# A change to a kernel

A Trainium2 kernel in Tile for eight cores. Each change is traced through the code before it is run; then its result is given, and at the end why.

## The inputs

From the reference program:

~~~python
kernel_name = 'mk_early_fusion_d1_tok_img1024_r4_a8685e'
~~~

The reference program's inputs, by name, type and shape, before any split over the cores:

~~~text
x: bfloat16 [8, 256, 64, 2]
txt: bfloat16 [8, 512, 256]
L0_tok_log_dt: bfloat16 [256]
L0_tok_inv_A_real: bfloat16 [256, 64]
L0_tok_A_imag: bfloat16 [256, 64]
L0_tok_B_ri: bfloat16 [256, 64, 2]
L0_attn_Wq: bfloat16 [256, 1024]
L0_attn_Wk: bfloat16 [256, 256]
L0_attn_Wv: bfloat16 [256, 256]
L0_attn_Wo: bfloat16 [1024, 256]
L0_ffn_Wr: bfloat16 [256, 8]
L0_ffn_br: bfloat16 [8]
L0_ffn_W1: bfloat16 [8, 256, 512]
L0_ffn_b1: bfloat16 [8, 512]
L0_ffn_W2: bfloat16 [8, 512, 256]
L0_ffn_b2: bfloat16 [8, 256]
~~~

## The kernel

This version passes the check below.

~~~python
import numpy as np
import concourse.bass as bass
import concourse.tile as tile
from concourse import mybir
from concourse.libnrt import PhysicalAddress, logical_to_physical_core_id
from concourse.replica_groups import get_dma_mask_from_physical
F32 = mybir.dt.float32
I32 = mybir.dt.int32
F16 = mybir.dt.float16
BF16 = mybir.dt.bfloat16
ACT = mybir.ActivationFunctionType
ALU = mybir.AluOpType
GROUPS = [list(range(8))]
EPS = 1e-5
NTXT = 512
NTOK = 256
L = 768
def input_shard_spec():
    c = ("core_a", "core_b", "hbm")
    return {
        "x": (None, c, None, None),
        "txt": (c, None, None),
        "L0_tok_log_dt": (c,),
        "L0_tok_inv_A_real": (c, None),
        "L0_tok_A_imag": (c, None),
        "L0_tok_B_ri": (c, None, None),
    }
def rope_table():
    inv = 1.0 / 10000.0 ** (np.arange(0, 64, 2, dtype=np.float64) / 64)
    f = np.arange(L, dtype=np.float64)[None, :] * inv[:, None]
    cos, sin = np.cos(f), np.sin(f)
    c64 = np.concatenate([cos, cos], 0)
    s64 = np.concatenate([-sin, sin], 0)
    return np.stack([np.tile(c64, (2, 1)), np.tile(s64, (2, 1))], 1).astype(np.float16)
NS = 15
def routing_tables():
    tri = np.triu(np.ones((128, 128)), 1).astype(np.float16)
    rows = np.zeros((128, 92), np.float32)
    rows[:, 0:4] = 128.0 * np.arange(4)
    rows[:, 4:68] = np.tril(np.ones((8, 8)), -1).reshape(-1)
    rows[:, 68:84] = np.arange(16)
    rows[0:8, 84:92] = np.eye(8)
    return tri, rows
def kernel(tc, ins, outs):
    nc = tc.nc
    out = outs[0]
    PS = bass.MemoryType.PSUM
    pe, dve, act, pool = nc.tensor, nc.vector, nc.scalar, nc.gpsimd
    cs_d = nc.inline_tensor(rope_table(), name="rope_cs")
    tri, rows = routing_tables()
    tri_d = nc.inline_tensor(tri, name="tri")
    rows_d = nc.inline_tensor(rows, name="rows")
    code_d = nc.inline_tensor(np.tile(7 - np.arange(16, dtype=np.int32) % 8, (128, 1)), name="code")
    slots_in = nc.dram_tensor("slots_in", [NS * 128, 256], F16)
    slots_out = nc.dram_tensor("slots_out", [NS * 128, 256], F16)
    idb_d = nc.inline_tensor(np.eye(128, dtype=np.float32), name="ident_f32")
    with (
        tc.tile_pool(name="w", bufs=1) as wp,
        tc.tile_pool(name="wk", bufs=2) as wk,
        tc.tile_pool(name="pp", bufs=1) as pp,
        tc.tile_pool(name="sh", bufs=1) as sh_pool,
        tc.tile_pool(name="sh2", bufs=1) as sh2_pool,
        tc.tile_pool(name="ps_s", bufs=2, space=PS) as ps_s,
        tc.tile_pool(name="ps_o", bufs=2, space=PS) as ps_o,
        tc.tile_pool(name="ps_m", bufs=2, space=PS) as ps_m,
    ):
        act.preload_act_table_set("natural_log_exp_and_others")
        txt_sb = wp.tile([128, 4, 256], BF16, name="txt_sb")
        nc.sync.dma_start(txt_sb[:], ins["txt"][0].rearrange("(t p) d -> p t d", p=128))
        idf = wp.tile([128, 128], F32, name="idf")
        nc.scalar.dma_start(idf[:], idb_d[:])
        wqk = wp.tile([128, 2, 1280], BF16, name="wqk")
        nc.sync.dma_start(wqk[:, :, 1024:1280], ins["L0_attn_Wk"][:, :].rearrange("(k p) n -> p k n", p=128))
        wq_src = ins["L0_attn_Wq"][:, :].rearrange("(k p) (a s g d) -> p k a s g d", p=128, a=2, s=2, g=4)
        wq_dst = wqk[:, :, 0:1024].rearrange("p k (a g s d) -> p k a g s d", a=2, g=4, s=2)
        def load_wq(a):
            for s in range(2):
                for k in range(2):
                    nc.sync.dma_start(wq_dst[:, k, a, :, s, :], wq_src[:, k, a, s])
        load_wq(0)
        a32 = wp.tile([32, 2, 64], BF16, name="a32")
        b32 = wp.tile([32, 64, 2], BF16, name="b32")
        ldt = wp.tile([32, 1], BF16, name="ldt")
        nc.scalar.dma_start(ldt[:], ins["L0_tok_log_dt"][:].unsqueeze(1))
        nc.scalar.dma_start(a32[:, 0, :], ins["L0_tok_inv_A_real"][:, :])
        nc.sync.dma_start(a32[:, 1, :], ins["L0_tok_A_imag"][:, :])
        cs = wp.tile([128, 2, L], F16, name="cs")
        nc.sync.dma_start(cs[:], cs_d[:, :, :])
        nc.sync.dma_start(b32[:], ins["L0_tok_B_ri"][:, :, :])
        xs = wp.tile([128, 2, 64, 2], BF16, name="xs")
        nc.sync.dma_start(
            xs[:], ins["x"][:, :, :, :].rearrange("c h n r -> (c h) (n r)").rearrange("(t p) f -> p t f", p=128)
            .rearrange("p t (n r) -> p t n r", r=2)
        )
        wv = wp.tile([128, 2, 256], BF16, name="wv")
        nc.sync.dma_start(wv[:], ins["L0_attn_Wv"][:, :].rearrange("(k p) n -> p k n", p=128))
        load_wq(1)
        wo = wp.tile([128, 8, 256], BF16, name="wo")
        wr = wp.tile([128, 2, 8], BF16, name="wr")
        br = wp.tile([128, 8], BF16, name="br")
        b1r = wp.tile([32, 128], BF16, name="b1r")
        b2s = wp.tile([128, 256], BF16, name="b2s")
        b1s = wp.tile([128, 512], BF16, name="b1s")
        wcat = wp.tile([128, 8, 2048], BF16, name="wcat")
        w1 = wcat[:, :, 0:1024].rearrange("p e (k n) -> p e k n", k=2)
        w2 = wcat[:, :, 1024:2048].rearrange("p e (k n) -> p e k n", k=4)
        zero = wp.tile([128, 256], F16, name="zero")
        tri_sb = wp.tile([128, 128], F16, name="tri_sb")
        ones = wp.tile([128, 128], F16, name="ones16")
        rows_sb = wp.tile([128, 92], F32, name="rows_sb")
        code = wp.tile([128, 16], I32, name="code_sb")
        for m in (zero, b1s, b2s):
            pool.memset(m[:], 0.0)
        pool.memset(ones[:], 1.0)
        def late_loads():
            nc.sync.dma_start(wo[:], ins["L0_attn_Wo"][:, :].rearrange("(k p) n -> p k n", p=128))
            nc.sync.dma_start(wr[:], ins["L0_ffn_Wr"][:, :].rearrange("(k p) n -> p k n", p=128))
            nc.sync.dma_start(br[:], ins["L0_ffn_br"][:].partition_broadcast(128))
            nc.sync.dma_start(b1r[:], ins["L0_ffn_b1"][:, :].rearrange("e (f p) -> (e f) p", p=128))
            nc.sync.dma_start(b2s[0:8, :], ins["L0_ffn_b2"][:, :])
            nc.sync.dma_start(code[:], code_d[:, :])
        def load_experts():
            for name, k, c, n in [("L0_ffn_W1", i, 512 * i, 512) for i in range(2)] + [("L0_ffn_W2", i, 1024 + 256 * i, 256) for i in range(4)]:
                nc.sync.dma_start(wcat[:, :, c:c + n], ins[name][:, k * 128:(k + 1) * 128, :].rearrange("e p n -> p e n"))
        late_loads()
        load_experts()
        nc.sync.dma_start(b1s[0:8, :], ins["L0_ffn_b1"][:, :])
        nc.sync.dma_start(tri_sb[:], tri_d[:, :])
        nc.sync.dma_start(rows_sb[:], rows_d[:, :])
        nc.sync.dma_start(slots_in[:, :].rearrange("(t p) d -> p t d", p=128), zero[:].unsqueeze(1).to_broadcast([128, NS, 256]))
        idh = wp.tile([128, 128], F16, name="idh")
        dve.tensor_copy(idh[:], idf[:])
        idb = wp.tile([128, 128], BF16, name="idb")
        dve.tensor_copy(idb[:], idf[:])
        idf_ones = wp.tile([128, 1], F32, name="ones")
        dve.memset(idf_ones[:], 1.0)
        wsw = wp.tile([128, 2, 1280], BF16, name="wsw")
        def swap_columns(c0, n):
            for kt in range(2):
                src = wqk[:, kt, c0:c0 + n].rearrange("p (h s d) -> p h s d", s=2, d=32)
                dst = wsw[:, kt, c0:c0 + n].rearrange("p (h s d) -> p h s d", s=2, d=32)
                for s in range(2):
                    dve.tensor_copy(dst[:, :, s, :], src[:, :, 1 - s, :])
        eps = wp.tile([128, 1], F32, name="eps")
        dve.memset(eps[:], EPS)
        xnT = wp.tile([128, 2, L], F16, name="xnT")
        qT = wp.tile([128, 8, L], F16, name="qT")
        kT = wp.tile([128, 2, 2, L], F16, name="kT")
        pool.memset(kT[64:128, :, 0, :], 0.0)
        pool.memset(kT[0:64, :, 1, :], 0.0)
        vt = wp.tile([128, 6, 4, 65], F16, name="vt")
        dve.memset(vt[:, :, :, 64:65], 1.0)
        xtok = wp.tile([128, 2, 256], F32, name="xtok")
        def copy(eng, dst, src):
            if eng is act:
                act.activation(dst, src, ACT.Copy)
            else:
                eng.tensor_copy(dst, src)
        def resid(t):
            return xtok[:, t, :] if t < 2 else txt_sb[:, t - 2, :]
        def layer_norm(srcs, dst, tag):
            n = len(srcs)
            mv = wk.tile([128, n, 2], F32, name="mv" + tag, tag="mv" + tag)
            for i, s in enumerate(srcs):
                st = wk.tile([128, 6], F32, name="st" + tag, tag="st")
                dve.bn_stats(st[:], s)
                dve.bn_aggr(mv[:, i, :], st[:])
            r = wk.tile([128, n], F32, name="rs" + tag, tag="rs" + tag)
            act.activation(r[:], mv[:, :, 1], ACT.Ln, bias=eps[:])
            act.activation(r[:], r[:], ACT.Exp, scale=-0.5)
            nb = wk.tile([128, n], F32, name="nb" + tag, tag="nb" + tag)
            dve.scalar_tensor_tensor(nb[:], mv[:, :, 0], -1.0, r[:], op0=ALU.mult, op1=ALU.mult)
            for i, s in enumerate(srcs):
                if i % 2 == 0:
                    act.activation(dst[:, i, :], s, ACT.Identity, scale=r[:, i:i + 1], bias=nb[:, i:i + 1])
                else:
                    dve.tensor_scalar(dst[:, i, :], s, r[:, i:i + 1], nb[:, i:i + 1], op0=ALU.mult, op1=ALU.add)
        def transpose_x(xn, n, dstT, c0, eng):
            pt = ps_m.tile([128, 2, n, 128], F16, name="pt", tag="m")
            for i in range(n):
                for k in range(2):
                    pe.transpose(pt[:, k, i, :], xn[:, i, k * 128:(k + 1) * 128], idh[:])
            copy(eng, dstT[:, :, c0:c0 + 128 * n], pt[:].rearrange("p k a b -> p k (a b)"))
        def project(cols, dst, add_eng):
            n = cols[0][2]
            m = len(cols)
            c0 = cols[0][1]
            sh = [128, m, n]
            t = wk.tile([128, 2, m, n], F16, name="t_rope", tag="t_rope", bufs=3)
            for v, w in enumerate((wqk, wsw)):
                ps = ps_m.tile([128, m, n], F32, name="ps_q", tag="m")
                for i, (j, _, _) in enumerate(cols):
                    for k in range(2):
                        pe.matmul(ps[:, i, :], w[:, k, j * 128:(j + 1) * 128], xnT[:, k, c0:c0 + n],
                                  start=k == 0, stop=k == 1)
                dve.tensor_tensor(t[:, v], ps[:], cs[:, v:v + 1, c0:c0 + n].to_broadcast(sh), op=ALU.mult)
            if isinstance(dst, list):
                for s in range(2):
                    rows = slice(64 * s, 64 * s + 64)
                    add_eng.tensor_tensor(dst[s], t[rows, 0], t[rows, 1], op=ALU.add)
                return
            return add_eng.tensor_tensor(dst, t[:, 0], t[:, 1], op=ALU.add)
        def project_v(t, eng):
            ps = ps_m.tile([128, 256], F32, name="ps_v", tag="m")
            for k in range(2):
                pe.matmul(ps[:], xnT[:, k, t * 128:(t + 1) * 128], wv[:, k, :], start=k == 0, stop=k == 1)
            copy(eng, vt[:, t, :, 0:64], ps[:].rearrange("p (v d) -> p v d", v=4))
        def scores(j, kt, c0):
            p = pp.tile([128, 2, 2, 256], BF16, name="p", tag="p", bufs=10)
            ps = ps_s.tile([128, 2, 2, 256], F32, name="ps_s", tag="s")
            kp = j // 4
            for i in range(2):
                for s in range(2):
                    pe.matmul(ps[:, s, i, :], kT[:, kp, s, (kt + i) * 128:(kt + i + 1) * 128],
                              qT[:, j, c0:c0 + 256], start=True, stop=True)
            act.activation(p[:], ps[:], ACT.Exp, scale=0.125)
            return p
        rinv = wp.tile([128, 6, 16], F32, name="rinv")
        on = wp.tile([128, 6, 16, 64], F16, name="on")
        part = sh2_pool.tile([128, 2, 8, 2, 2, 65], F32, name="part", offset=0)
        def weigh(j, pt):
            kp = j // 4
            po = ps_o.tile([128, 2, 2, 65], F32, name="po", tag="o")
            n = len(pt) * 8
            i = 0
            for kt in pt:
                for d in range(2):
                    for s in range(2):
                        for q in range(2):
                            pe.matmul(po[:, s, q, :], pt[kt][:, s, d, q * 128:(q + 1) * 128], vt[:, kt + d, 2 * kp + s, :],
                                      start=i == 0, stop=i >= n - 4, skip_group_check=True)
                            i += 1
            return po
        def normalise(j, po, t0, eng):
            kp, g = divmod(j, 4)
            hv = rinv[:, t0:t0 + 2, 8 * kp:8 * kp + 8].rearrange("p t (s g) -> p s t g", g=4)[:, :, :, g]
            dve.reciprocal(hv, po[:, :, :, 64])
            ov = on[:, t0:t0 + 2, 8 * kp:8 * kp + 8, :].rearrange("p t (s g) d -> p s t g d", g=4)[:, :, :, g, :]
            eng.tensor_tensor(ov, po[:, :, :, 0:64], hv.unsqueeze(3).to_broadcast([128, 2, 2, 64]), op=ALU.mult)
        h2 = wp.tile([128, 6, 256], F32, name="h2")
        def out_proj(t):
            pt = ps_m.tile([128, 8, 128], F16, name="pt_o", tag="m")
            flat = on[:, t].rearrange("p h d -> p (h d)")
            for i in range(8):
                pe.transpose(pt[:, i, :], flat[:, i * 128:(i + 1) * 128], idh[:])
            oT = wk.tile([128, 8, 128], F16, name="oT", tag="oT")
            copy(act, oT[:], pt[:])
            ph = ps_m.tile([128, 256], F32, name="ps_h", tag="m")
            for i in range(8):
                pe.matmul(ph[:], oT[:, i, :], wo[:, i, :], start=i == 0, stop=i == 7)
            dve.tensor_tensor(h2[:, t, :], ph[:], resid(t), op=ALU.add)
        for h in range(2):
            xn_txt = wk.tile([128, 2, 256], F16, name="xn_txt", tag="xn")
            layer_norm([txt_sb[:, 2 * h + i, :] for i in range(2)], xn_txt, "a")
            transpose_x(xn_txt, 2, xnT, NTOK + 256 * h, dve)
        def project_k_txt(kp, eng):
            project([(8 + kp, NTOK, NTXT)], [kT[64 * s:64 * s + 64, kp:kp + 1, s, NTOK:L] for s in range(2)], eng)
        def project_q(j, c0, eng):
            return project([(j, c0, 256), (j + 1, c0, 256)], qT[:, j:j + 2, c0:c0 + 256], eng)
        swap_columns(1024, 256)
        project_k_txt(0, dve)
        swap_columns(0, 512)
        project_q(0, 256, dve)
        for t in range(2, 6):
            project_v(t, act)
        z = wk.tile([128, 2, 16], F32, name="z", bufs=1)
        s2 = wk.tile([128, 4, 16], F32, name="s2", bufs=1)
        Bs = wk.tile([128, 2, 1, 16], F32, name="Bs", bufs=1)
        C = wk.tile([128, 2, 8, 16], F16, name="C", bufs=1)
        E = wk.tile([128, 2, 4, 16], F32, name="E", bufs=1)
        BE = wk.tile([128, 2, 4, 16], F16, name="BE", bufs=1)
        W = sh_pool.tile([128, 2, 33, 16], F32, name="W", offset=0)
        T = sh_pool.tile([128, 2, 16, 16], F32, name="cT", offset=4224)
        U = sh_pool.tile([128, 2, 16, 16], F32, name="cU", offset=6272)
        snd = sh_pool.tile([128, 8, 2, 32], F32, name="snd", offset=4224)
        rcv = sh_pool.tile([128, 8, 2, 32], F32, name="rcv", offset=6272)
        Tp = sh_pool.tile([128, 2, 8, 16], F32, name="cTp", offset=20608)
        Up = sh_pool.tile([128, 2, 8, 16], F32, name="cUp", offset=21632)
        W16 = sh_pool.tile([128, 2, 16, 64], F16, name="W16", offset=8320)
        V16 = sh_pool.tile([128, 2, 33, 16], F16, name="V16", offset=22656)
        T16 = sh_pool.tile([128, 2, 32, 16], F16, name="T16", offset=12416)
        U16 = sh_pool.tile([128, 2, 32, 16], F16, name="U16", offset=14464)
        G16 = sh_pool.tile([128, 2, 4, 8, 16], F16, name="G16", offset=16512)
        def cmul(eng, dr, di, a, b, shape):
            m = shape[2]
            ar = a.to_broadcast(shape)
            t, u = (T16, U16) if a.dtype == F16 else (T, U) if eng is dve else (Tp, Up)
            t, u = t[:, :, 0:m, :], u[:, :, 0:m, :]
            eng.tensor_tensor(t, ar, b[:, 0:1].to_broadcast(shape), op=ALU.mult)
            eng.tensor_tensor(u, ar, b[:, 1:2].to_broadcast(shape), op=ALU.mult)
            eng.tensor_tensor(dr, t[:, 0], u[:, 1], op=ALU.subtract)
            eng.tensor_tensor(di, t[:, 1], u[:, 0], op=ALU.add)
        def tok_inputs():
            pr = ps_o.tile([128, 5, 16], F32, name="pr", tag="o")
            for hh in range(2):
                idc = idb[0:32, hh * 16:hh * 16 + 16]
                o = slice(hh * 64, hh * 64 + 64)
                pe.matmul(pr[o, 0, :], ldt[:].to_broadcast([32, 64]), idc, start=True, stop=True)
                pe.matmul(pr[o, 1, :], a32[:, 0, :], idc, start=True, stop=True)
                pe.matmul(pr[o, 2, :], a32[:, 1, :], idc, start=True, stop=True)
                pe.matmul(pr[o, 3, :], b32[:, :, 0], idc, start=True, stop=True)
                pe.matmul(pr[o, 4, :], b32[:, :, 1], idc, start=True, stop=True)
            pc = ps_o.tile([128, 2, 2, 64], F32, name="pc", tag="o")
            idv = idb[:].rearrange("p (c h j) -> p c h j", c=4, h=2)
            for hh in range(2):
                for r in range(2):
                    for t in range(2):
                        pe.matmul(pc[hh * 64:hh * 64 + 64, r, t, :], xs[:, t, :, r], idv[:, :, hh, :], start=True, stop=True)
            prs = wk.tile([128, 5, 16], F32, name="prs", bufs=1)
            act.activation(prs[:, 0:2], pr[:, 0:2, :], ACT.Exp)
            act.activation(prs[:, 2:5], pr[:, 2:5, :], ACT.Copy)
            act.activation(C[:], pc[:].rearrange("p r t (c j) -> p r (t c) j", j=16), ACT.Copy)
            dve.tensor_copy(Bs[:, :, 0, :], prs[:, 3:5, :])
            dve.scalar_tensor_tensor(z[:, 0, :], prs[:, 1, :], -0.5, prs[:, 0, :], op0=ALU.mult, op1=ALU.mult)
            dve.scalar_tensor_tensor(z[:, 1, :], prs[:, 2, :], 0.5, prs[:, 0, :], op0=ALU.mult, op1=ALU.mult)
        def tok_mobius():
            zz = wk.tile([128, 2, 16], F32, name="zz", bufs=1)
            dve.tensor_tensor(zz[:], z[:], z[:], op=ALU.mult)
            dve.tensor_tensor(s2[:, 0, :], zz[:, 0, :], zz[:, 1, :], op=ALU.add)
            dve.tensor_scalar(s2[:, 3, :], s2[:, 0, :], -1.0, 1.0, op0=ALU.mult, op1=ALU.add)
            dve.scalar_tensor_tensor(s2[:, 1, :], z[:, 0, :], -2.0, s2[:, 0, :], op0=ALU.mult, op1=ALU.add)
            dve.tensor_scalar(s2[:, 1, :], s2[:, 1, :], 1.0, None, op0=ALU.add)
            dve.reciprocal(s2[:, 2, :], s2[:, 1, :])
            pool.memset(W[:, 0, 0, :], 1.0)
            pool.memset(W[:, 1, 0, :], 0.0)
            dve.tensor_tensor(W[:, 0, 1, :], s2[:, 3, :], s2[:, 2, :], op=ALU.mult)
            dve.scalar_tensor_tensor(W[:, 1, 1, :], z[:, 1, :], 2.0, s2[:, 2, :], op0=ALU.mult, op1=ALU.mult)
        def tok_powers(m):
            cmul(pool if m < 16 else dve, W[:, 0, m + 1:2 * m + 1, :], W[:, 1, m + 1:2 * m + 1, :],
                 W[:, :, 1:m + 1, :], W[:, :, m:m + 1, :], [128, 2, m, 16])
        def tok_late_powers():
            pool.tensor_copy(E[:, :, 0, :], W[:, :, 0, :])
            cmul(pool, E[:, 0, 1:2, :], E[:, 1, 1:2, :], W[:, :, 32:33, :], W[:, :, 32:33, :], [128, 2, 1, 16])
            cmul(pool, E[:, 0, 2:3, :], E[:, 1, 2:3, :], E[:, :, 1:2, :], E[:, :, 1:2, :], [128, 2, 1, 16])
            cmul(pool, E[:, 0, 3:4, :], E[:, 1, 3:4, :], E[:, :, 1:2, :], E[:, :, 2:3, :], [128, 2, 1, 16])
            cmul(pool, BE[:, 0], BE[:, 1], E[:], Bs[:], [128, 2, 4, 16])
            act.activation(V16[:], W[:], ACT.Copy)
            for r in range(2):
                act.activation(W16[:, r, :, 0:33].rearrange("p j a -> p a j"), W[:, r], ACT.Copy)
        def tok_table():
            d = [W16[:, r, :, 33:64].rearrange("p j a -> p a j") for r in range(2)]
            cmul(dve, d[0], d[1], V16[:, :, 1:32, :], V16[:, :, 32:33, :], [128, 2, 31, 16])
        def tok_coeffs():
            sh = [128, 4, 8, 16]
            c = [C[:, r:r + 1].to_broadcast(sh) for r in range(2)]
            be = [BE[:, r].unsqueeze(2).to_broadcast(sh) for r in range(2)]
            t, u = (x[:].rearrange("p r (c k) j -> p (r c) k j", k=8)[:, 0:4] for x in (T16, U16))
            t2 = T16[:].rearrange("p r (c k) j -> p (r c) k j", k=8)[:, 4:8]
            u2 = U16[:].rearrange("p r (c k) j -> p (r c) k j", k=8)[:, 4:8]
            dve.tensor_tensor(t, c[0], be[0], op=ALU.mult)
            dve.tensor_tensor(u, c[1], be[1], op=ALU.mult)
            dve.tensor_tensor(G16[:, 0], t, u, op=ALU.subtract)
            dve.tensor_tensor(t2, c[0], be[1], op=ALU.mult)
            dve.tensor_tensor(u2, c[1], be[0], op=ALU.mult)
            dve.scalar_tensor_tensor(G16[:, 1], t2, -1.0, u2, op0=ALU.mult, op1=ALU.subtract)
        kps = []
        def tok_kernel(part):
            if not kps:
                kps.extend(p.tile([128, 16, 2, 8], F32, name="kps", tag=t) for p, t in ((ps_o, "o"), (ps_m, "m")))
            for j in range(4 * part, 4 * part + 4):
                for bh in range(2):
                    for r in range(2):
                        for hh in range(2):
                            h = slice(hh * 64, hh * 64 + 64)
                            rhs = G16[h, r, :, :, j].rearrange("p (k b) c -> p k b c", b=2)[:, :, bh, :]
                            pe.matmul(kps[hh][bh * 64:bh * 64 + 64, j], W16[h, r, j, :], rhs, start=r == 0, stop=r == 1)
        def tok_send():
            for hh in range(2):
                act.activation(snd[:, :, :, hh * 16:hh * 16 + 16].rearrange("p c k j -> p j k c"), kps[hh][:], ACT.Copy, scale=2.0)
            with tc.collective(replica_groups=GROUPS, shared_outs=[rcv[:]], sems=1) as cc:
                inc = cc.remote_dma_broadcast_einops(
                    rcv[:].rearrange("p c k h -> p c (k h)"), snd[:].rearrange("p c k h -> p c (k h)"),
                    remote_sem=cc.sems[0], rearrange="R P S F -> S P R F")
                cc.wait_inc(cc.sems[0], inc, acquire=[rcv[:]])
        b1T = wp.tile([128, 8, 4], F32, name="b1T")
        def ffn_setup():
            pb1 = ps_m.tile([128, 32], F32, name="pb1", tag="m")
            pe.matmul(pb1[:], b1r[:], idb[0:32, 0:32], start=True, stop=True)
            dve.tensor_copy(b1T[:].rearrange("p e f -> p (e f)"), pb1[:])
        x2T = wp.tile([128, 2, L], F16, name="x2T")
        gate = wp.tile([128, 6, 8], F32, name="gate")
        acc = h2
        def norm2(t0, nt, sparse=False):
            xn = xn2[:, t0 - 2:t0] if sparse else wk.tile([128, 2, 256], F16, name="xn2", tag="xn2", bufs=1)
            layer_norm([h2[:, t0 + i, :] for i in range(nt)], xn, "c%d" % nt)
            transpose_x(xn, nt, x2T, t0 * 128, dve)
        chosen = wp.tile([128, 2, 4, 8], F32, name="chosen")
        keep16 = wp.tile([128, 4, 8], F16, name="keep16")
        gate2 = wp.tile([128, 4, 2], F32, name="gate2")
        xn2 = wp.tile([128, 4, 256], F16, name="xn2s")
        def route(t0, nt, sparse=False):
            pl = ps_m.tile([128, 4, 8], F32, name="pl", tag="m")
            lg = wk.tile([128, 4, 8], F32, name="lg", tag="lg")
            m8 = wk.tile([128, 4, 8], F32, name="m8", tag="m8")
            for i in range(nt):
                for k in range(2):
                    pe.matmul(pl[:, i, :], x2T[:, k, (t0 + i) * 128:(t0 + i + 1) * 128], wr[:, k, :], start=k == 0, stop=k == 1)
            dve.tensor_tensor(lg[:, 0:nt], pl[:, 0:nt], br[:].unsqueeze(1).to_broadcast([128, nt, 8]), op=ALU.add)
            li = lg[:, 0:nt].rearrange("p t e -> p (t e)").bitcast(I32)
            dve.scalar_tensor_tensor(li, li, -8, code[:, 0:8 * nt], op0=ALU.bitwise_and, op1=ALU.bitwise_or)
            for i in range(nt):
                dve.max(m8[:, i, :], lg[:, i, :])
            sh = [128, nt, 8]
            if sparse:
                i = t0 - 2
                top = m8[:, 0:nt, 0:2]
                for c in range(2):
                    dve.tensor_tensor(chosen[:, c, i:i + nt], lg[:, 0:nt], m8[:, 0:nt, c:c + 1].to_broadcast(sh), op=ALU.is_equal)
                dve.tensor_tensor(keep16[:, i:i + nt], lg[:, 0:nt], m8[:, 0:nt, 1:2].to_broadcast(sh), op=ALU.is_ge)
                g = gate2[:, i:i + nt]
                dve.tensor_tensor(g, top, m8[:, 0:nt, 0:1].to_broadcast([128, nt, 2]), op=ALU.subtract)
                act.activation(g, g, ACT.Exp)
                sm = wk.tile([128, 4], F32, name="sm", tag="sm")
                dve.reduce_sum(sm[:, 0:nt], g, axis=mybir.AxisListType.X)
                dve.reciprocal(sm[:, 0:nt], sm[:, 0:nt])
                dve.tensor_tensor(g, g, sm[:, 0:nt].unsqueeze(2).to_broadcast([128, nt, 2]), op=ALU.mult)
                return
            keep = wk.tile([128, 4, 8], F32, name="keep", tag="keep")
            ex = wk.tile([128, 4, 8], F32, name="ex", tag="ex")
            dve.tensor_tensor(keep[:, 0:nt], lg[:, 0:nt], m8[:, 0:nt, 1:2].to_broadcast(sh), op=ALU.is_ge)
            dve.tensor_tensor(ex[:, 0:nt], lg[:, 0:nt], m8[:, 0:nt, 0:1].to_broadcast(sh), op=ALU.subtract)
            act.activation(ex[:, 0:nt], ex[:, 0:nt], ACT.Exp)
            dve.tensor_tensor(ex[:, 0:nt], ex[:, 0:nt], keep[:, 0:nt], op=ALU.mult)
            sm = wk.tile([128, 4], F32, name="sm", tag="sm")
            dve.reduce_sum(sm[:, 0:nt], ex[:, 0:nt], axis=mybir.AxisListType.X)
            dve.reciprocal(sm[:, 0:nt], sm[:, 0:nt])
            dve.tensor_tensor(gate[:, t0:t0 + nt, :], ex[:, 0:nt], sm[:, 0:nt].unsqueeze(2).to_broadcast(sh), op=ALU.mult)
        def bias2(t0, nt):
            g16 = wk.tile([128, 4, 8], F16, name="g16", tag="g16")
            dve.tensor_copy(g16[:, 0:nt], gate[:, t0:t0 + nt, :])
            pg = ps_m.tile([8, 4, 128], F16, name="pg", tag="m")
            for i in range(nt):
                pe.transpose(pg[:, i, :], g16[:, i, :], idh[:])
            gT = wk.tile([8, 4, 128], F16, name="gT", tag="gT", bufs=1)
            dve.tensor_copy(gT[:, 0:nt], pg[:, 0:nt])
            for i in range(0, nt, 2):
                pa = ps_m.tile([128, 2, 256], F32, name="pa", tag="m")
                for q in range(2):
                    pe.matmul(pa[:, q, :], gT[:, i + q, :], b2s[0:8, :], start=True, stop=True)
                dve.tensor_tensor(acc[:, t0 + i:t0 + i + 2, :], pa[:], h2[:, t0 + i:t0 + i + 2, :], op=ALU.add)
        res = wp.tile([128, 6, 256], BF16, name="res")
        def relu(eng, dst, src, b):
            if eng is act:
                act.activation(dst, src, ACT.Relu, bias=b)
            else:
                dve.tensor_scalar(dst, src, b, 0.0, op0=ALU.add, op1=ALU.max)
        def expert_in(e, t0, hT, engs, wide):
            if wide:
                pw = ps_s.tile([128, 4, 256], F32, name="pw", tag="s")
            for f2 in range(2):
                ph = pw[:, 2 * f2:2 * f2 + 2, :] if wide else ps_m.tile([128, 2, 256], F32, name="ph", tag="m")[:]
                for f in range(2):
                    for k in range(2):
                        c = (2 * f2 + f) * 128
                        pe.matmul(ph[:, f, :], w1[:, e, k, c:c + 128], x2T[:, k, t0 * 128:t0 * 128 + 256],
                                  start=k == 0, stop=k == 1)
                for f in range(2):
                    relu(engs[f2], hT[:, 2 * f2 + f, :], ph[:, f, :], b1T[:, e, 2 * f2 + f:2 * f2 + f + 1])
        def expert_out(e, t0, hT):
            py = ps_o.tile([128, 2, 256], F32, name="py", tag="o")
            for q in range(2):
                for f in range(4):
                    pe.matmul(py[:, q, :], hT[:, f, q * 128:(q + 1) * 128], w2[:, e, f, :], start=f == 0, stop=f == 3)
            for q in range(2):
                t = t0 + q
                dst = acc[:, t, :] if e < 7 else res[:, t, :]
                dve.scalar_tensor_tensor(dst, py[:, q, :], gate[:, t, e:e + 1], acc[:, t, :], op0=ALU.mult, op1=ALU.add)
        def ffn_steps(t0, wide):
            tiles = {}
            def enter(e):
                tiles[e] = wk.tile([128, 4, 256], BF16, name="hT", tag="hT", bufs=3)
                expert_in(e, t0, tiles[e], [act, dve], wide)
            def step(e):
                if e + 1 < 8:
                    enter(e + 1)
                expert_out(e, t0, tiles[e])
            def start():
                norm2(t0, 2)
                enter(0)
                route(t0, 2)
            def second():
                enter(1)
                bias2(t0, 2)
                expert_out(0, t0, tiles[0])
            steps = [lambda: out_proj(t0), lambda: out_proj(t0 + 1), start, second]
            steps += [lambda e=e: step(e) for e in range(1, 8)]
            steps.append(lambda: send(t0 // 2, 1))
            return steps
        posi = wp.tile([128, 2, 4], I32, name="posi")
        own = wp.tile([1, 16], I32, name="own")
        oh = wp.tile([128, 16], F16, name="oh")
        AX = mybir.AxisListType.X
        def small(shape, name):
            return wk.tile([128] + shape, F32, name=name, bufs=1)
        def dispatch():
            pc = ps_m.tile([128, 2, 4, 8], F32, name="pc", tag="m")
            pe.matmul(pc[:, 0], tri_sb[:], keep16[:], start=True, stop=False, skip_group_check=True)
            for i in range(3):
                pe.matmul(pc[:, 0, i + 1:4], ones[:], keep16[:, i:i + 1].to_broadcast([128, 3 - i, 8]),
                          start=False, stop=False, skip_group_check=True)
            pe.matmul(pc[:, 1], ones[:], keep16[:], start=False, stop=True, skip_group_check=True)
            tot, nt, base, end = (small([8], n) for n in ("tot", "nt", "base", "end"))
            dve.reduce_sum(tot[:], pc[:, 1].rearrange("p i e -> p e i"), axis=AX)
            cmp = small([8, 4], "cmp")
            dve.tensor_tensor(cmp[:], tot[:].unsqueeze(2).to_broadcast([128, 8, 4]),
                              rows_sb[:, 0:4].unsqueeze(1).to_broadcast([128, 8, 4]), op=ALU.is_gt)
            dve.reduce_sum(nt[:], cmp[:], axis=AX)
            lm = small([8, 8], "lm")
            dve.tensor_tensor(lm[:], nt[:].unsqueeze(1).to_broadcast([128, 8, 8]),
                              rows_sb[:, 4:68].rearrange("p (a b) -> p a b", a=8), op=ALU.mult)
            dve.reduce_sum(base[:], lm[:], axis=AX)
            pos8 = small([4, 8], "pos8")
            dve.scalar_tensor_tensor(pos8[:], base[:].unsqueeze(1).to_broadcast([128, 4, 8]), 128.0, pc[:, 0],
                                     op0=ALU.mult, op1=ALU.add)
            pm = small([2, 4, 8], "pm")
            dve.tensor_tensor(pm[:], chosen[:], pos8[:].unsqueeze(1).to_broadcast([128, 2, 4, 8]), op=ALU.mult)
            pos = small([2, 4], "pos")
            dve.reduce_sum(pos[:], pm[:], axis=AX)
            dve.tensor_copy(posi[:], pos[:])
            puts = []
            for i in range(4):
                for c in range(2):
                    put = pool.indirect_dma_start(slots_in[:, :], bass.IndirectOffsetOnAxis(ap=posi[:, c, i:i + 1], axis=0), xn2[:, i, :], None)
                    for other in puts:
                        tc.declare_no_dep(put.ins, other.ins, reason="no two pairs share a slot")
                    puts.append(put)
            for i in range(0, NS, 3):
                nc.sync.dma_start(xg[:, i:i + 3, :], slots_in[i * 128:(i + 3) * 128, :].rearrange("(t p) d -> p t d", p=128))
            dve.tensor_tensor(end[:], base[:], nt[:], op=ALU.add)
            ge = wk.tile([1, 16, 8], F32, name="ge", bufs=1)
            dve.tensor_tensor(ge[:], end[0:1].unsqueeze(1).to_broadcast([1, 16, 8]),
                              rows_sb[0:1, 68:84].unsqueeze(2).to_broadcast([1, 16, 8]), op=ALU.is_le)
            own_f = wk.tile([1, 16], F32, name="own_f", bufs=1)
            dve.reduce_sum(own_f[:], ge[:], axis=AX)
            dve.tensor_scalar(own[:], own_f[:], 7.0, None, op0=ALU.min)
            be = small([2, 8], "be")
            dve.tensor_tensor(be[:, 0], base[:], rows_sb[:, 84:92], op=ALU.mult)
            dve.tensor_tensor(be[:, 1], end[:], rows_sb[:, 84:92], op=ALU.mult)
            be1 = small([2], "be1")
            dve.reduce_sum(be1[:], be[:], axis=AX)
            lt = small([16], "lt")
            dve.tensor_scalar(lt[:], rows_sb[:, 68:84], be1[:, 1:2], None, op0=ALU.is_lt)
            dve.scalar_tensor_tensor(oh[:], rows_sb[:, 68:84], be1[:, 0:1], lt[:], op0=ALU.is_ge, op1=ALU.mult)
            for i in range(3):
                slots_weights(i)
        def slots_weights(i):
            e = nc.values_load(own[0:1, i:i + 1], engines=[mybir.EngineType.SP], min_val=0, max_val=7,
                               skip_runtime_bounds_check_because="a count of comparisons, clamped to 7 above")
            wt[i] = wt_bufs[i % 3]
            nc.sync.dma_start(wt[i][:], wcat[:, bass.ds(e, 1), :].rearrange("p e n -> p (e n)"))
        wt, xt, ht, yt = {}, {}, {}, {}
        xg = sh_pool.tile([128, NS, 256], F16, name="xg", offset=0)
        yg = sh_pool.tile([128, 2, 4, 256], F16, name="yg", offset=7680)
        wt_bufs = [sh_pool.tile([128, 2048], BF16, name="wt%d" % i, offset=11776 + 4096 * i) for i in range(3)]
        def slots_enter(i):
            pt = ps_m.tile([128, 2, 128], F16, name="pt_s", tag="m")
            for k in range(2):
                pe.transpose(pt[:, k, :], xg[:, i, k * 128:(k + 1) * 128], idh[:])
            xt[i] = wk.tile([128, 2, 128], F16, name="xgT", tag="xgT", bufs=3)
            dve.tensor_copy(xt[i][:], pt[:])
        def slots_hidden(i):
            ph = ps_m.tile([128, 4, 128], F32, name="ph_s", tag="m")
            for f in range(4):
                c = slice(f * 128, (f + 1) * 128)
                pe.matmul(ph[:, f, :], b1s[:, c], oh[:, i:i + 1].to_broadcast([128, 128]), start=True, stop=False)
                for k in range(2):
                    pe.matmul(ph[:, f, :], wt[i][:, k * 512 + f * 128:k * 512 + (f + 1) * 128], xt[i][:, k, :], start=False, stop=k == 1)
            ht[i] = wk.tile([128, 4, 128], BF16, name="hT_s", tag="hT_s", bufs=3)
            if i % 2:
                act.activation(ht[i][:], ph[:], ACT.Relu)
            else:
                dve.tensor_scalar(ht[i][:], ph[:], 0.0, None, op0=ALU.max)
        def slots_leave(i):
            py = ps_o.tile([128, 256], F32, name="py_s", tag="o")
            pe.matmul(py[:], oh[:, i:i + 1].to_broadcast([128, 128]), b2s[:], start=True, stop=False)
            for f in range(4):
                pe.matmul(py[:], ht[i][:, f, :], wt[i][:, 1024 + f * 256:1024 + (f + 1) * 256], start=False, stop=f == 3)
            if i + 3 < NS:
                slots_weights(i + 3)
            j = i // 3
            if i % 3 == 0:
                yt[j] = wk.tile([128, 3, 256], F16, name="yt", tag="yt")
            copy(dve if i % 2 else act, yt[j][:, i % 3, :], py[:])
            if i % 3 == 2:
                nc.sync.dma_start(slots_out[j * 384:(j + 1) * 384, :].rearrange("(t p) d -> p t d", p=128), yt[j][:])
        def fetch():
            for i in range(4):
                for c in range(2):
                    pool.indirect_dma_start(yg[:, c, i, :], None, slots_out[:, :], bass.IndirectOffsetOnAxis(ap=posi[:, c, i:i + 1], axis=0))
        def combine(i):
            dve.scalar_tensor_tensor(acc[:, 2 + i, :], yg[:, 0, i, :], gate2[:, i, 0:1], h2[:, 2 + i, :], op0=ALU.mult, op1=ALU.add)
            dve.scalar_tensor_tensor(res[:, 2 + i, :], yg[:, 1, i, :], gate2[:, i, 1:2], acc[:, 2 + i, :], op0=ALU.mult, op1=ALU.add)
        def join():
            for i in range(4):
                combine(i)
            send(1, 2)
        def slot_steps():
            def st(i):
                if i < NS:
                    slots_enter(i)
                if 0 < i <= NS:
                    slots_hidden(i - 1)
                if i > 1:
                    slots_leave(i - 2)
            return [lambda i=i: st(i) for i in range(NS + 2)]
        lands = sh2_pool.tile([128, 8, 2, 512], BF16, name="lands", offset=0)
        def send(b0, n):
            src = res[:, 2 * b0:2 * (b0 + n), :].rearrange("p t d -> p (t d)")
            land = lands[:].rearrange("p c b d -> p (c b d)")[:, 0:8 * n * 512].rearrange("p (c d) -> p c d", c=8)
            with tc.collective(replica_groups=GROUPS, shared_outs=[land], sems=1, alternate_barrier_sems=True) as cc:
                for arm in tc.SwitchCoreId([mybir.EngineType.Pool]):
                    rank = arm.logical % 8
                    phys = [logical_to_physical_core_id(arm.logical - rank + r, arm.node_id_4) for r in range(8)]
                    root = PhysicalAddress.from_phys(phys[0], node_id=arm.node_id_4)
                    cc.remote_dma(land[:, rank, :], src, remote_sem=cc.sems[0], pid=root.pnc, routing_id=root.rid,
                                  dma_engine_mask=get_dma_mask_from_physical(arm.pa.phys, phys[0]))
                    if rank == 0:
                        total = sum(bin(get_dma_mask_from_physical(p, phys[0])).count("1") for p in phys)
                        cc.wait_inc(cc.sems[0], total, acquire=[land])
            for q in range(2 * n):
                t = 2 * b0 + q
                nc.sync.dma_start(out[:, t * 128:(t + 1) * 128, :].rearrange("c p d -> p c d"),
                                  land[:, :, q * 256:(q + 1) * 256])
        def weave(units, steps):
            done = 0
            for i, u in enumerate(units):
                u()
                want = min(len(steps), -(-len(steps) * (i + 1) // (len(units) * 3 // 4)))
                while done < want:
                    steps[done]()
                    done += 1
        def image_tokens():
            pt = ps_m.tile([128, 2, 256], F32, name="pt_tok", tag="m")
            rcl = wk.tile([128, 2, 8, 32], F32, name="rcl", tag="t_rope", bufs=3)
            dve.tensor_copy(rcl[:].rearrange("p k c h -> p c k h"), rcv[:])
            for t in range(2):
                for k in range(2):
                    pe.transpose(pt[:, t, k * 128:(k + 1) * 128],
                                 rcl[:, k, 4 * t:4 * t + 4, :].rearrange("p c h -> p (c h)"), idf[:])
            dve.tensor_copy(xtok[:], pt[:])
            xn_tok = wk.tile([128, 2, 256], F16, name="xn_tok", tag="xn")
            layer_norm([xtok[:, i, :] for i in range(2)], xn_tok, "b")
            transpose_x(xn_tok, 2, xnT, 0, dve)
            project([(8, 0, 256), (9, 0, 256)], [kT[64 * s:64 * s + 64, 0:2, s, 0:256] for s in range(2)], dve)
            for t in range(2):
                project_v(t, dve)
        def text_block(b, steps):
            P = {}
            def finish(j):
                po = weigh(j, {kt: P[j, kt] for kt in (2, 4)})
                dve.tensor_copy(part[:, b, j], po[:])
            def u(j, kt):
                P[j, kt] = scores(j, kt, 256 + 256 * b)
                if kt == 4 and j:
                    finish(j - 1)
            weave([lambda j=j, kt=kt: u(j, kt) for j in range(8) for kt in (2, 4)], steps)
            finish(7)
        def image_key_block(b, steps):
            P = {}
            def finish(j):
                po = weigh(j, {0: P[j]})
                dve.tensor_tensor(part[:, b, j], po[:], part[:, b, j], op=ALU.add)
                normalise(j, part[:, b, j], 2 + 2 * b, pool)
            def u(j):
                P[j] = scores(j, 0, 256 + 256 * b)
                if j:
                    finish(j - 1)
            weave([lambda j=j: u(j) for j in range(8)], steps)
            finish(7)
        def image_query_block(steps):
            P = {}
            def finish(j):
                normalise(j, weigh(j, {kt: P[j, kt] for kt in (2, 4, 0)}), 0, dve)
            def u(j, kt):
                P[j, kt] = scores(j, kt, 0)
                if kt == 4 and j:
                    finish(j - 1)
            weave([lambda j=j, kt=kt: u(j, kt) for j in range(8) for kt in (2, 4, 0)], steps)
            finish(7)
        def row_sum_check():
            flat = rinv[:].rearrange("p t h -> p (t h)")
            ok = wk.tile([128, 96], F32, name="ok", bufs=1)
            bad = wk.tile([128, 1], F32, name="bad", bufs=1)
            bads = wk.tile([128, 8], F32, name="bads", bufs=1)
            dve.tensor_scalar(ok[:], flat, 1e-30, None, op0=ALU.is_gt)
            dve.scalar_tensor_tensor(ok[:], flat, 1e25, ok[:], op0=ALU.is_lt, op1=ALU.mult)
            dve.tensor_reduce(bad[:], ok[:], axis=mybir.AxisListType.X, op=ALU.min)
            dve.tensor_scalar(bad[:], bad[:], -1.0, 1.0, op0=ALU.mult, op1=ALU.add)
            with tc.collective(replica_groups=GROUPS, shared_outs=[bads[:]], sems=1) as cc:
                inc = cc.remote_dma_broadcast_einops(bads[:].unsqueeze(2), bad[:], remote_sem=cc.sems[0], repeat="R p f -> S p R f")
                cc.wait_inc(cc.sems[0], inc, acquire=[bads[:]])
            pn = ps_m.tile([1, 8], F32, name="pn", tag="m")
            pe.matmul(pn[:], idf_ones[:], bads[:], start=True, stop=True)
            num = wk.tile([1, 1], F32, name="num", bufs=1)
            dve.reduce_sum(num[:], pn[:], axis=mybir.AxisListType.X)
            flag = wk.tile([1, 1], mybir.dt.int32, name="flag", bufs=1)
            dve.tensor_copy(flag[:], num[:])
            return nc.values_load(flag[:], min_val=0, max_val=1024)
        def exact_attention(t, j, s):
            kp, g = divmod(j, 4)
            hd = slice(64 * s, 64 * s + 64)
            ps = [ps_s.tile([128, 512], F32, name="ps_x", tag="s"), ps_o.tile([128, 256], F32, name="ps_y", tag="o")]
            m = wk.tile([128, 3], F32, name="m_x", tag="m_x")
            P = wk.tile([128, L], F16, name="p_x", tag="p_x", bufs=1)
            for i, (k0, n) in enumerate(((0, 512), (512, 256))):
                pe.matmul(ps[i][:], qT[hd, j, t * 128:(t + 1) * 128], kT[hd, kp, s, k0:k0 + n], start=True, stop=True)
                dve.reduce_max(m[:, i:i + 1], ps[i][:], axis=mybir.AxisListType.X)
            dve.tensor_tensor(m[:, 2:3], m[:, 0:1], m[:, 1:2], op=ALU.max)
            dve.tensor_scalar(m[:, 2:3], m[:, 2:3], -0.125, None, op0=ALU.mult)
            act.activation(P[:, 0:512], ps[0][:], ACT.Exp, scale=0.125, bias=m[:, 2:3])
            act.activation(P[:, 512:768], ps[1][:], ACT.Exp, scale=0.125, bias=m[:, 2:3])
            pt = ps_m.tile([128, 6, 128], F16, name="pt_x", tag="m")
            for k in range(6):
                pe.transpose(pt[:, k, :], P[:, k * 128:(k + 1) * 128], idh[:])
            PT = wk.tile([128, 6, 128], F16, name="pT_x", tag="pT_x", bufs=1)
            dve.tensor_copy(PT[:], pt[:])
            po = ps_m.tile([128, 65], F32, name="po_x", tag="m")
            for k in range(6):
                pe.matmul(po[:], PT[:, k, :], vt[:, k, 2 * kp + s, :], start=k == 0, stop=k == 5)
            h = 8 * kp + 4 * s + g
            dve.reciprocal(rinv[:, t, h:h + 1], po[:, 64:65])
            dve.tensor_scalar(on[:, t, h, :], po[:, 0:64], rinv[:, t, h:h + 1], None, op0=ALU.mult)
        def q6():
            project_q(6, 256, dve)
        tok_inputs()
        tok_mobius()
        for m in (1, 2, 4, 8):
            tok_powers(m)
        project_q(2, 256, dve)
        project_k_txt(1, dve)
        swap_columns(512, 512)
        text_block(0, [
            lambda: tok_powers(16), lambda: project_q(4, 256, dve), tok_late_powers, tok_table, q6, tok_coeffs,
            *(lambda i=i: tok_kernel(i) for i in range(4)), tok_send, lambda: None, lambda: project_q(0, 512, pool), lambda: None])
        text_block(1, [lambda j=j: project_q(j, 512, pool) for j in (2, 4, 6)] + [ffn_setup, image_tokens]
                   + [lambda: None] * 5)
        image_key_block(0, [lambda j=j: project_q(j, 0, pool) for j in range(0, 8, 2)])
        def enter_ffn(t0):
            norm2(t0, 2, True)
            route(t0, 2, True)
        none = lambda: None
        image_key_block(1, [lambda: out_proj(2), lambda: out_proj(3), lambda: enter_ffn(2)])
        for i in range(8):
            pool.memset(lands[:, i], 0.0)
        ss, sc = slot_steps(), ffn_steps(0, True)
        image_query_block([lambda: out_proj(4), lambda: out_proj(5), lambda: enter_ffn(4), dispatch])
        order = [ss[0], sc[0], ss[1], sc[1], ss[2], ss[3], sc[2]]
        order += ss[4:7] + [sc[3]] + ss[7:11] + [sc[4]] + ss[11:15] + [sc[5]] + ss[15:]
        order += [fetch] + sc[6:9] + [join] + sc[9:]
        for i, f in enumerate(order):
            f()
            if i == 6:
                unsafe = row_sum_check()
        with tc.If(unsafe > 0):
            for t in range(6):
                for j in range(8):
                    for s in range(2):
                        exact_attention(t, j, s)
            for t0 in (2, 4, 0):
                for f in ffn_steps(t0, False):
                    f()
~~~

## The check

Each version is built for the chip and then run in the instruction-level simulator with its race detector on. The run must end, and the outputs must be finite and agree with the reference within bounds. A version can fail by a data race, a semaphore race, a deadlock, NaN or inf, wrong values, a read of memory that it has not written, or a refusal by the build. The simulator fills memory that was never written with NaN and refuses most reads of bytes that still belong to an earlier tile. Tile gives a tile its slot at its first write; tiles of one tag take their slots in the order in which the code first writes them, while other ready work may be reordered; a deadlock over slots is found when the kernel is built.

## Change 1, to the kernel above

~~~diff
--- before.py
+++ after.py
@@ -60,6 +60,7 @@
         tc.tile_pool(name="pp", bufs=1) as pp,
         tc.tile_pool(name="sh", bufs=1) as sh_pool,
         tc.tile_pool(name="sh2", bufs=1) as sh2_pool,
+        tc.tile_pool(name="sh3", bufs=1) as sh3_pool,
         tc.tile_pool(name="ps_s", bufs=2, space=PS) as ps_s,
         tc.tile_pool(name="ps_o", bufs=2, space=PS) as ps_o,
         tc.tile_pool(name="ps_m", bufs=2, space=PS) as ps_m,
@@ -216,7 +217,10 @@
             act.activation(p[:], ps[:], ACT.Exp, scale=0.125)
             return p
         rinv = wp.tile([128, 6, 16], F32, name="rinv")
-        on = wp.tile([128, 6, 16, 64], F16, name="on")
+        on_img = wp.tile([128, 2, 16, 64], F16, name="on_img")
+        on_txt = sh3_pool.tile([128, 4, 16, 64], F16, name="on_txt", offset=0)
+        def on(t):
+            return on_img[:, t:] if t < 2 else on_txt[:, t - 2:]
         part = sh2_pool.tile([128, 2, 8, 2, 2, 65], F32, name="part", offset=0)
         def weigh(j, pt):
             kp = j // 4
@@ -235,12 +239,12 @@
             kp, g = divmod(j, 4)
             hv = rinv[:, t0:t0 + 2, 8 * kp:8 * kp + 8].rearrange("p t (s g) -> p s t g", g=4)[:, :, :, g]
             dve.reciprocal(hv, po[:, :, :, 64])
-            ov = on[:, t0:t0 + 2, 8 * kp:8 * kp + 8, :].rearrange("p t (s g) d -> p s t g d", g=4)[:, :, :, g, :]
+            ov = on(t0)[:, 0:2, 8 * kp:8 * kp + 8, :].rearrange("p t (s g) d -> p s t g d", g=4)[:, :, :, g, :]
             eng.tensor_tensor(ov, po[:, :, :, 0:64], hv.unsqueeze(3).to_broadcast([128, 2, 2, 64]), op=ALU.mult)
         h2 = wp.tile([128, 6, 256], F32, name="h2")
         def out_proj(t):
             pt = ps_m.tile([128, 8, 128], F16, name="pt_o", tag="m")
-            flat = on[:, t].rearrange("p h d -> p (h d)")
+            flat = on(t)[:, 0].rearrange("p h d -> p (h d)")
             for i in range(8):
                 pe.transpose(pt[:, i, :], flat[:, i * 128:(i + 1) * 128], idh[:])
             oT = wk.tile([128, 8, 128], F16, name="oT", tag="oT")
@@ -603,10 +607,11 @@
                 if i > 1:
                     slots_leave(i - 2)
             return [lambda i=i: st(i) for i in range(NS + 2)]
+        land_img = sh3_pool.tile([128, 8, 512], BF16, name="land_img", offset=0)
         lands = sh2_pool.tile([128, 8, 2, 512], BF16, name="lands", offset=0)
         def send(b0, n):
             src = res[:, 2 * b0:2 * (b0 + n), :].rearrange("p t d -> p (t d)")
-            land = lands[:].rearrange("p c b d -> p (c b d)")[:, 0:8 * n * 512].rearrange("p (c d) -> p c d", c=8)
+            land = lands[:].rearrange("p c b d -> p c (b d)") if n == 2 else land_img[:]
             with tc.collective(replica_groups=GROUPS, shared_outs=[land], sems=1, alternate_barrier_sems=True) as cc:
                 for arm in tc.SwitchCoreId([mybir.EngineType.Pool]):
                     rank = arm.logical % 8
@@ -719,7 +724,7 @@
                 pe.matmul(po[:], PT[:, k, :], vt[:, k, 2 * kp + s, :], start=k == 0, stop=k == 5)
             h = 8 * kp + 4 * s + g
             dve.reciprocal(rinv[:, t, h:h + 1], po[:, 64:65])
-            dve.tensor_scalar(on[:, t, h, :], po[:, 0:64], rinv[:, t, h:h + 1], None, op0=ALU.mult)
+            dve.tensor_scalar(on(t)[:, 0, h, :], po[:, 0:64], rinv[:, t, h:h + 1], None, op0=ALU.mult)
         def q6():
             project_q(6, 256, dve)
         tok_inputs()
@@ -744,8 +749,9 @@
             pool.memset(lands[:, i], 0.0)
         ss, sc = slot_steps(), ffn_steps(0, True)
         image_query_block([lambda: out_proj(4), lambda: out_proj(5), lambda: enter_ffn(4), dispatch])
-        order = [ss[0], sc[0], ss[1], sc[1], ss[2], ss[3], sc[2]]
-        order += ss[4:7] + [sc[3]] + ss[7:11] + [sc[4]] + ss[11:15] + [sc[5]] + ss[15:]
+        for i in range(2):
+            pool.memset(land_img[:, 4 * i:4 * i + 4], 0.0)
+        order = sc[:2] + ss[:3] + [sc[2]] + ss[3:5] + [sc[3]] + ss[5:9] + [sc[4]] + ss[9:13] + [sc[5]] + ss[13:]
         order += [fetch] + sc[6:9] + [join] + sc[9:]
         for i, f in enumerate(order):
             f()
~~~

### Trace

1. Hunks, in order.
 a. A new pool `sh3_pool`, SBUF, `bufs=1`.
 b. `on` [128, 6, 16, 64] F16 in `wp` becomes `on_img` [128, 2, 16, 64] in `wp` and `on_txt` [128, 4, 16, 64] in `sh3_pool` at `offset=0`, behind a helper `on(t)`.
 c. `normalise` writes through `on(t0)[:, 0:2, ...]`.
 d. `out_proj` reads `on(t)[:, 0]`.
 e. `land_img` [128, 8, 512] BF16 in `sh3_pool` at `offset=0`; `send` uses all of `lands` for n = 2 and `land_img` otherwise.
 f. `exact_attention` writes `on(t)[:, 0, h, :]`.
 g. After `image_query_block`, two Pool memsets of `land_img`; the first lines of `order` are rebuilt.

2. Space. Old `on`: 6 × 16 × 64 × 2 = 12288 bytes per partition. New: `on_img` 4096, and `sh3_pool` holds `on_txt` 4 × 1024 × 2 = 8192 over `land_img` 8 × 512 × 2 = 8192. The sum is 12288 again, so there is no growth.

3. Indices of `on(t)`. `normalise` is called with t0 = 2 and 4 from `image_key_block` and 0 from `image_query_block`. `on_txt[:, 0:]` cut to 0:2 covers t = 2, 3; `on_txt[:, 2:]` cut to 0:2 covers t = 4, 5; `on_img[:, 0:]` covers t = 0, 1. `out_proj(5)` reads `on_txt[:, 3:][:, 0]`, and `out_proj(1)` reads `on_img[:, 1:][:, 0]`. Each row has the writer it had before, with the same dtype, and Pool still reads only the SBUF tile `part`. Indices agree.

4. Shape of `land`. For n = 2, `"p c b d -> p c (b d)"` gives [128, 8, 1024]; `src` is `res[:, 2:6, :]` flattened, 1024 wide. For n = 1, `land_img[:]` is [128, 8, 512] and `src` is 512 wide. `land[:, rank, :]` and `land[:, :, q * 256:(q + 1) * 256]` both index three dimensions, q up to 3 or 1. Is every byte of the n = 2 landing written? `lands` is still memset over all eight indices, and each of eight ranks fills its row at the root. Legal.

5. The new order. `sc[:2] + ss[:3] + [sc[2]] + ss[3:5] + [sc[3]] + ss[5:9] + [sc[4]] + ss[9:13] + [sc[5]] + ss[13:]` uses ss 0 to 16 once each and sc 0 to 5 once each; `sc[6:9]` and `sc[9:]` finish sc 6 to 11. Within each list the order is unchanged. Slot step 0 enters tile 0, step 2 leaves tile 0 and calls `slots_weights(3)`; the other list does not touch `wt`. At `i == 6` the entry is `ss[3]`, and `row_sum_check` reads `rinv`, whose 96 columns were all written by the three blocks before. `sc[11]`, the n = 1 send, still comes after `join`. Nothing is dropped or doubled.

6. Does the Pool memset of `land_img` come after the last read of `on_txt` on the straight path? Text reads are `out_proj(2)` and `out_proj(3)` in the steps of `image_key_block(1, ...)`, and `out_proj(4)` and `out_proj(5)` in those of `image_query_block`. The memsets stand after `image_query_block`. On this path the two lifetimes do not cross: `on_txt`, then `land_img`.

7. Are there accesses to `on_txt` after the memsets? Hunk f: under `with tc.If(unsafe > 0)`, the loop `for t in range(6)` calls `exact_attention(t, j, s)`, and for t = 2 to 5 its last line writes `on(t)[:, 0, h, :]`, that is `on_txt`. First such trip: t = 2, j = 0, s = 0 writes `on_txt[:, 0, 0, :]`. Then `for t0 in (2, 4, 0)` runs `ffn_steps(t0, False)`, whose first two steps are `out_proj(t0)` and `out_proj(t0 + 1)`; for t0 = 2 and 4 they read `on_txt`. So `on_txt`'s accessors include instructions inside the If, behind everything in `order`. The block is traced at build whatever `unsafe` turns out to be.

8. What does this do to the slot? `land_img` covers the same bytes 0 to 8191 of `sh3_pool`, so it can take its place at its first write, `pool.memset(land_img[:, 0:4], 0.0)`, only when `on_txt` has been released. A release depends on all accessors of the tile, so it stands behind the `dve.tensor_scalar` writes and PE transposes of the If block. The chain is: memset of `land_img` waits for the release of `on_txt`; that release waits for accesses in the If; the If is scheduled as one unit.

9. Can the If run before the memset of `land_img`, breaking the cycle? Inside it, `ffn_steps(2, False)` ends with `send(1, 1)`, which takes `land_img` through `shared_outs=[land]` and reads it into `out`. The If unit therefore itself accesses `land_img`, whose first write is the memset outside and before it. Those sends must follow the memset and the earlier n = 1 `send(0, 1)` by the dependencies on `land_img`. The memset thus waits for the If and the If for the memset. No order satisfies both.

10. Does the passing kernel have the same shape? There, `lands` overlays `part` in `sh2_pool`; `part` is used only in `text_block` and `image_key_block`, and `exact_attention` accumulates in `po` and writes `on`, which sat alone in `wp`. `W`, `snd`, `rcv`, `xg`, `wt_bufs` in `sh_pool` likewise have no accessor in the If from the overlaid generation. So no earlier tile came back to life after its successor; `on_txt` is the first.

11. If the bytes were instead merely tracked by address, the fallback would write `on_txt` over `land_img` and then receive into `land_img` in `send(1, 1)` before `out_proj(4)` reads `on_txt`, an ownership or value fault, though only where `unsafe > 0`. That is possible only on the untaken path; the cycle of steps 8 and 9 is met at build on every run.

12. Weighing. The arithmetic, indices, shapes and reordered steps hold. The fault is that `on_txt` is still needed in the If block while `land_img`, which takes its bytes, is first written ahead of it and used in it. The forecast is a slot deadlock found while the kernel is built. The remaining doubt is how the builder treats tiles at explicit overlapping offsets when a late accessor sits in an If.

Verdict before the run: it deadlocks (chance of passing: 8 in 100).

### Result

The version deadlocked.

~~~text
concourse.bass_interp.DeadlockException: Deadlock detected!
Tile land_img_328 (needed by I-2230, InstMemset from kernel.py::753) is waiting for a slot of tag 'offset=0 bytes=8192 bufs=1 align_bytes=32' of pool 'sh3' (bufs=1); all of that tag's slots are held by on_txt_200.
If the tiles on a line above must be live at the same time, raise bufs= for their tag or give some of them another tag.
If tiles on the same bytes must be live at the same time, give one of them other bytes, for example with offset= or a larger ring window.
Core 0, ins I-3638, InstRemoteDMABroadcastHostgenTriggerAnt from kernel.py::615 deadlocked waiting for instruction I-2231, InstMemset from kernel.py::753 to complete in instruction I-3638
Core 0, ins I-3638, InstRemoteDMABroadcastHostgenTriggerAnt from kernel.py::615 deadlocked waiting for instruction I-2230, InstMemset from kernel.py::753 to complete in instruction I-3638
Core 0, ins I-3640, BassTileSwitchBlock from kernel.py::616 deadlocked waiting for instruction I-2231, InstMemset from kernel.py::753 to complete in instruction I-3640
Core 0, ins I-3640, BassTileSwitchBlock from kernel.py::616 deadlocked waiting for instruction I-2230, InstMemset from kernel.py::753 to complete in instruction I-3640
Core 0, ins I-3640, BassTileSwitchBlock from kernel.py::616 deadlocked waiting for instruction I-3638, InstRemoteDMABroadcastHostgenTriggerAnt from kernel.py::615 to complete in instruction I-3640
Core 0, ins I-4217, InstDMACopy from kernel.py::627 deadlocked waiting for instruction I-2231, InstMemset from kernel.py::753 to complete in instruction I-4217
Core 0, ins I-4217, InstDMACopy from kernel.py::627 deadlocked waiting for instruction I-3905, InstRemoteWaitInc from kernel.py::624 to complete in instruction I-4217
Core 0, ins I-4217, InstDMACopy from kernel.py::627 deadlocked waiting for instruction I-4056, InstRemoteWaitInc from kernel.py::624 to complete in instruction I-4217
Core 0, ins I-4217, InstDMACop
~~~

## Trying a fix

Steps 7 to 9 found this fault: `land_img_328`, needed by memset I-2230 at line 753, waits for the 8192 bytes held by `on_txt_200`. A repair must end `on_txt` before the memset; the fallback can use dead `sh_pool` bytes instead.

~~~diff
--- before.py
+++ after.py
@@ -221,5 +221,6 @@
         on_txt = sh3_pool.tile([128, 4, 16, 64], F16, name="on_txt", offset=0)
         def on(t):
-            return on_img[:, t:] if t < 2 else on_txt[:, t - 2:]
+            return on_img[:, t:] if t < 2 else on_text[-1][:, t - 2:]
+        on_text = [on_txt]
         part = sh2_pool.tile([128, 2, 8, 2, 2, 65], F32, name="part", offset=0)
         def weigh(j, pt):
@@ -759,4 +760,5 @@
                 unsafe = row_sum_check()
         with tc.If(unsafe > 0):
+            on_text.append(sh_pool.tile([128, 4, 16, 64], F16, name="on_again", offset=0))
             for t in range(6):
                 for j in range(8):
~~~

`on_txt` now ends with `out_proj(5)`, ahead of the memset. `on_again` takes bytes 0 to 8191 of `sh_pool`, over `xg` and 512 bytes of `yg`, whose last reads precede the If; the pool does not grow. The fallback writes all 4 x 16 x 64 elements before reading them. The remaining risk is the separate landing tile: the n = 2 and n = 1 collectives no longer share bytes, so less orders their signals. Chance of passing: 77 in 100.

The patched version passed the check.

The pass confirms that ending `on_txt` before the memset frees the slot; the patched version was not run on a chip. The try says that a repair must do this, which is too strict: as the message says, giving one of the two tiles other bytes would also end the wait. The patch cures the fault: the fallback's text rows now have their own tile, and `land_img` stays in `sh3`, so nothing of the change is given up. The result does not show whether the fallback ran, so its values are argued from the code, and nothing tested the new `order` alone. The code shows no other place to mend.

## Why change 1 failed

The deciding rule is one of Tile: a tile keeps its slot until all its accessors are done, and those traced inside an If count, whether or not the If is taken. The memset then waits for the If, while the three n = 1 sends in the If must follow the memset.

Before the change `on` had bytes of its own in `wp`, so its accesses in the fallback held up no other tile.

On a chip. The build stops while the instructions are being ordered, so no program exists and nothing reaches a chip.

The trace in hindsight. The forecast was right. Steps 7 to 9 decided it. Recounted: 4096 + 8192 = 12288 bytes; 17 slot steps and 12 other steps once each; entry 6 of `order` is `ss[3]`. These hold. Step 3 is wrong where it says that Pool reads only `part`: in `normalise` Pool also reads `rinv` through `hv`, which is in SBUF too, so nothing turns on it. Step 11 rested on a supposition about tracking by address; the message settles that a slot is what is waited for, and with the code it answers the doubt in step 12: a tile at an explicit offset holds its slot for its accessors in the If too. In the patched version the order that step 11 feared cannot harm the text rows, because the fallback keeps them in `sh_pool`, apart from `land_img`.

To carry over. When a change lays one Tile tile over another's bytes, look for accessors of the earlier tile in every later block, a rarely taken If included, because its slot is released only after the last of them.
